# A change to a kernel

A Trainium2 kernel in raw Bass for eight cores. Each change is traced through the code before it is run; then its result is given, and at the end why.

## The inputs

The reference program's inputs, by name, type and shape, before any split over the cores:

~~~text
L0_attn_hidden_states: float32 [1, 1024, 256]
L0_attn_W_qkvz: float32 [256, 12288]
L0_attn_W_ba: float32 [256, 64]
L0_attn_conv_w: float32 [8192, 4]
L0_attn_dt_bias: float32 [32]
L0_attn_A_log: float32 [32]
L0_attn_norm_weight: float32 [128]
L0_attn_W_out: float32 [4096, 256]
L0_ffn_w_router: float32 [256, 16]
L0_ffn_we1: float32 [16, 256, 128]
L0_ffn_we3: float32 [16, 256, 128]
L0_ffn_we2: float32 [16, 128, 256]
L0_ffn_ws1: float32 [256, 512]
L0_ffn_ws3: float32 [256, 512]
L0_ffn_ws2: float32 [512, 256]
L0_c: float32 [1, 256]
L0_wmod: float32 [256, 1536]
~~~

## The kernel

This version passes the check below. Parts that the changes do not touch are left out, as marked.

~~~python
import numpy as np
import concourse.bass as bass
from concourse import mybir
from contextlib import ExitStack
F32 = mybir.dt.float32
F32R = mybir.dt.float32r
ALU = mybir.AluOpType
ACT = mybir.ActivationFunctionType
AX = mybir.AxisListType
CORES = 8
T, D = 1024, 256
C = 128
NC = T // C
OWN = NC - 1
KT = D // 128
NP = 16
# ... lines 17 to 19 left out
TAPS = 4
# ... lines 21 to 23 left out
HB = 64
BB = 16
QB = 2 * BB
NB = C // BB
UG = 8
NU = 2 * NC
# ... lines 30 to 51 stand in the diff
    "acc": (416,),
}
POOL_SLOTS = {
    "split": (90,), "triangle": (149, 164), "roots": (221,), "scale": (449,),
}
SP_SLOTS = {
    "weights": (-60,), "decays": (46,), "gather": (120,), "blocks_in": (126,), "out_weights": (100,),
    "blocks_out": (148,), "scatter": (160,),
}
FIRST = ("gate_rows", "decays_turned", "products_turned", "exps", "decay", "gates", "residual_gates", "softplus", "beta",
# ... lines 62 to 72 stand in the diff
C_ONE = C_MASK + QB
C_N = C_ONE + 1
class Count:
    def __init__(self, sem, per):
        self.sem, self.per, self.passed = sem, per, {}
    def need(self, eng, n, k):
        value = n * self.per + k
        if value > self.passed.get(eng, 0):
            eng.wait_ge(self.sem, value)
            self.passed[eng] = value
def adaln_block(nc, x, valid, w_qkvz, w_ba, conv_w, dt_bias, a_log, norm_w, w_out, w_router, we1, we3, we2,
                ws1, ws3, ws2, c_in, wmod, consts, d_alpha, d_last, d_blocks, d_inverses, out):
    ctx = ExitStack()
    with ctx:
        def sb(name, shape, dtype=F32):
            return ctx.enter_context(nc.sbuf_tensor(name, shape, dtype))
        def sem(name):
            return ctx.enter_context(nc.semaphore(name))
        def counted(name, per):
            return Count(sem(name), per)
        cst = sb("cst", [128, C_N])
# ... lines 94 to 98 left out
        wo = [sb(f"wo{i}", [128, 2, D]) for i in range(3)]
# ... lines 100 to 102 left out
        cq = sb("cq", [128, C])
        kT = [sb(f"kT{i}", [128, NC, C]) for i in range(3)]
        qT = [sb(f"qT{i}", [128, C]) for i in range(3)]
# ... lines 106 to 112 stand in the diff
        km = sb("km", [128, NU, C])
        vp = [sb(f"vp{i}", [128, NC, 2, C]) for i in range(2)]
        nt = [sb(f"nt{i}", [128, BB, BB]) for i in range(2)]
        xg = [sb(f"xg{i}", [128, BB, BB]) for i in range(2)]
        pg = sb("pg", [128, BB, BB])
        xd = sb("xd", [128, NU, QB])
        xt = sb("xt", [128, NU, HB])
        xc = sb("xc", [128, NU, QB])
        yc = sb("yc", [128, NU, HB])
        xf = sb("xf", [128, NU, C])
        xo = sb("xo", [128, 2, C])
        gk = [sb(f"gk{i}", [128, NU, C]) for i in range(2)]
        st = sb("st", [128, 2, C])
        rr = sb("rr", [128, 2, C])
        uu = sb("uu", [128, 2, C])
        o1 = sb("o1", [128, 2, C])
        o2 = sb("o2", [128, 2, C])
        ogt = sb("ogt", [128, 2, C])
        tab = sb("tab", [128, NP, 3, 2, NC])
        nk = [sb(f"nk{i}", [128, 5, NC]) for i in range(3)]
        sj = sb("sj", [128, 2, NC])
        wl = [sb(f"wl{i}", [128, 2, NC]) for i in range(2)]
        half = sb("half", [128, 2, NC])
        ss = sb("ss", [128, 4, 2])
# ... lines 137 to 140 left out
        vld = sb("vld", [128, NC])
        gate = sb("gate", [128, 2, D])
        acc = sb("acc", [128, D])
# ... lines 144 to 150 stand in the diff
            return ap.broadcast_to(shape)
        flags = {}
        def flag(name):
            if name not in flags:
                flags[name] = sem(name)
            return flags[name]
        steps = {}
        def link(eng, name, ins):
            steps[name] = steps.get(name, 0) + 1
# ... lines 160 to 167 left out
        full = {part: counted(f"{part}_filled", len(PE_SLOTS[part])) for part in A_PARTS + I_PARTS}
        k_copied, v0_copied, v1_copied = (counted(f"{w}_copied", 2) for w in ("keys", "first_values", "second_values"))
        qz_done = counted("query_and_gate_copied", 1)
        k_tap = counted("key_tap_added", 2)
        v_tap = [counted(f"value_tap_added{h}", 2) for h in range(2)]
        q_tap = counted("query_tap_added", 2)
        k_conv, q_conv, v_conv = (counted("key_conv", 1), counted("query_conv", 1),
# ... lines 175 to 182 stand in the diff
        rs_ready = counted("roots_ready", 2)
        lt_ready = counted("decay_products_ready", 4)
        kk_copied = counted("key_products_scaled", 4)
# ... lines 186 to 190 left out
        base = counted("substitution_steps", 2 * (BB - 1))
        inverses_stored, xd_in = counted("inverses_in_dram", 16), counted("inverses_placed", 16 * NB)
        turned = counted("blocks_turned", 2)
# ... lines 194 to 210 stand in the diff
            for i, fill in enumerate(fills):
                banks[fill] = ring[i % len(ring)]
                before[fill] = fills[i - len(ring)] if i >= len(ring) else None
# ... lines 214 to 268 left out
        block = ctx.enter_context(nc.Block())
        @block.sync
        def _(sp):
# ... lines 272 to 275 left out
            for i, slot in enumerate((0, 1, 3, 4)):
                sp.dma_start(wmod_sb[:, :, i * D:(i + 1) * D], wm_v[:, :, slot, :]).then_inc(flag("wmod_loaded"), 16)
            sp.dma_start(cst[:, :], consts).then_inc(flag("consts_loaded"), 16)
# ... lines 279 to 282 left out
            for i, slot in enumerate((2, 5)):
                sp.dma_start(wgate_sb[:, :, i * D:(i + 1) * D], wm_v[:, :, slot, :]).then_inc(flag("wgate_loaded"), 16)
            sp.dma_start(nw[:, :], norm_w.unsqueeze(1)).then_inc(flag("nw_loaded"), 16)
            def weights(n):
# ... lines 287 to 294 left out
                sp.dma_start(cw[par][:, 0:1, :], cw_v[:, NP + n:NP + n + 1, :]).then_inc(cw_in[par].sem, 16)
                sp.dma_start(cw[par][:, 1:2, :], cw_v[:, n:n + 1, :]).then_inc(cw_in[par].sem, 16)
                sp.dma_start(cw[par][:, 2:4, :], cw_v[:, 2 * (NP + n):2 * (NP + n) + 2, :]).then_inc(cw_in[par].sem, 16)
            def decays(n):
# ... lines 299 to 302 left out
            def out_weights(n):
                wo_full.need(sp, n - 3, 1)
                sp.dma_start(wo[n % 3][:, :, :], wo_v[:, 2 * n:2 * n + 2, :]).then_inc(wo_in[n % 3].sem, 16)
# ... lines 306 to 321 left out
            def scatter(n):
# ... lines 323 to 327 left out
                for b in range(NB):
                    at = BB * (b % 2)
# ... lines 330 to 351 left out
            sp.dma_start(x_own, x_v[:, OWN, :]).then_inc(flag("own_loaded"), 16)
# ... lines 353 to 362 left out
            v_conv[1].need(sp, NP - 1, 1)
            v_silu[0].need(sp, NP - 1, 1)
            for i in range(2, 4):
                sp.dma_start(e_w3[i], e3[:, i * QE:(i + 1) * QE]).then_inc(flag("w_loaded_experts1"), 16)
            full["vt"].need(sp, NP - 1, 4)
            k_silu.need(sp, NP - 1, 1)
            for h in range(2):
                v_silu[h].need(sp, NP - 1, 1)
            sp.dma_start(s_w1, s1).then_inc(flag("w_loaded_shared"), 16)
# ... lines 372 to 378 stand in the diff
                sp.dma_start(e_w3[i], e3[:, i * QE:(i + 1) * QE]).then_inc(flag("w_loaded_experts0"), 16)
            sp.wait_ge(flag("out_ready"), 1)
            sp.dma_start(out, acc2[:, :]).then_inc(flag("out_stored"), 16)
            sp.wait_ge(flag("out_stored"), 16)
        PE = nc.tensor
        @block.tensor
        def _(pe):
            pe.wait_ge(flag("wmod_loaded"), 64)
            pe.wait_ge(flag("silu_c"), 1)
            for j in range(4):
                for h in range(2):
                    for k in range(KT):
                        at = j * D + 128 * h
# ... lines 392 to 394 left out
            pe.wait_ge(flag("consts_loaded"), 16)
# ... lines 396 to 411 left out
            def fill(n, part, j=0):
                held = before[n, part, j]
                if held is not None:
                    read = drained[held[1]]
                    read.need(pe, held[0], (held[2] + 1) * read.per // full[held[1]].per)
                return bank_of(n, part, j)
# ... lines 418 to 423 left out
            def blocks(b, at, g, lhs, rhs, rows=(0, QB, HB, HB + QB), shift=0):
                for i in range(UG):
                    u = UG * g + i
                    for p in rows:
                        last = PE.matmul(b[p + shift:p + shift + QB, at + QB * i:at + QB * (i + 1)], lhs(u, p), rhs(u, p),
                                         start=True, stop=True)
                return last
            def block(t):
                return lambda u, p: t[p:p + QB, u, 0:QB]
            def turned_block(u, p):
                at = QB if p == HB + QB else 0
                return xt[p:p + QB, u, at:at + QB]
            def part(n, name, j):
                keys, a = kT[n % 3], am[n % 2]
# ... lines 438 to 453 left out
                elif name == "products_turned":
                    pe.wait_ge(flag("products_ready"), 1)
                    pe.wait_ge(flag("gates_stored"), 1)
                    for c in range(NC):
                        last = PE.transpose(bank[6][:, NH * c:NH * (c + 1)], eT[:, c, :], ident[0:NH, 0:NH])
                    last.then_inc(flag("products_turned"), 1)
                elif name in ("k", "v0", "v1"):
                    b = fill(n, name, j)
                    split.need(pe, n, 1)
# ... lines 463 to 474 stand in the diff
                    for i in range(4):
                        c = 4 * j + i
                        last = PE.matmul(b[:, C * i:C * (i + 1)], keys[:, c, :], keys[:, c, :], start=True, stop=True)
                    last.then_inc(full["kk"].sem, 1)
                elif name == "qz":
                    b = fill(n, name)
                    w_in[n % 2].need(pe, n // 2, 16)
                    for k in range(KT):
                        PE.matmul(b[:, 0:QT], wq[n % 2][:, k, QCOL:QCOL + 128], h_own[:, k, :],
# ... lines 484 to 487 left out
                    last.then_inc(full["qz"].sem, 1)
                elif name == "kq":
# ... lines 490 to 493 left out
                    PE.matmul(b[:, C:C + 1], sq_q[:, :], ones, start=True, stop=True).then_inc(full["kq"].sem, 1)
                elif name == "vt":
# ... lines 496 to 501 left out
                    last.then_inc(full["vt"].sem, 1)
                elif name == "y0":
# ... lines 504 to 508 left out
                    blocks(b, 0, j, lambda u, p: a[p:p + QB, u, p:p + QB], block(xc)).then_inc(
                        full["y0"].sem, 1)
                elif name == "kt":
# ... lines 512 to 514 left out
                    last.then_inc(full["kt"].sem, 1)
                elif name == "u0":
                    b = fill(n, name, j)
                    yc_ready.need(pe, n, j + 1)
                    blocks(b, 0, j, block(xd), block(yc)).then_inc(
                        full["u0"].sem, 1)
                elif name == "y1":
                    b = fill(n, name, j)
                    xc_added.need(pe, n, j + 1)
                    blocks(b, 0, j, lambda u, p: a[p:p + QB, u, p + QB:p + 2 * QB], block(xc), (0, HB), QB).then_inc(
                        full["y1"].sem, 1)
                elif name == "u1":
# ... lines 527 to 561 stand in the diff
                                         start=True, stop=True)
                    last.then_inc(full["xo"].sem, 1)
                elif name == "gr":
                    c = j
                    for h in range(2):
                        if c:
                            r_ready.need(pe, n, 2 * (c - 1) + h + 1)
                        else:
# ... lines 570 to 587 stand in the diff
                    acc_done.need(pe, n - 1, 1)
                    for h in range(2):
                        last = PE.matmul(OB[:, 256 + C * h:256 + C * (h + 1)], qT[n % 3][:, :], st[:, h, :],
                                         start=True, stop=True)
                    last.then_inc(qs_full.sem, 1)
                elif name == "pu":
                    xo_done.need(pe, n, 1)
                    ogt_ready.need(pe, n - 1, 1)
                    acc_done.need(pe, n - 1, 1)
                    for h in range(2):
                        r_ready.need(pe, n, 2 * (OWN - 1) + h + 1)
# ... lines 599 to 605 stand in the diff
                elif name == "wo":
# ... lines 607 to 613 stand in the diff
            pe.wait_ge(flag("rows_normed1"), 1)
            for k in range(KT):
                last = PE.transpose(bank[0][:, 128 * k:128 * (k + 1)], x2[:, 128 * k:128 * (k + 1)], ident)
# ... lines 617 to 619 left out
            for k in range(KT):
                last = PE.matmul(bank[1][:, 0:NE], h2[:, k, :], wr_sb[:, k, :], start=(k == 0), stop=(k == KT - 1))
# ... lines 622 to 635 left out
            def down(t):
# ... lines 637 to 639 left out
                PE.matmul(bank[6 + t % 2][:, 0:D], gT[:, t % 4, :], expert(t)[2], start=True, stop=True).then_inc(
# ... lines 641 to 647 left out
        def _(act):
            A = nc.scalar.activation
            act.wait_ge(flag("c_loaded"), 16)
            A(scT, cT, ACT.Silu).then_inc(flag("silu_c"), 1)
            act.wait_ge(flag("mods_stored"), 1)
            for c in range(NC):
                act.wait_ge(flag("rows_turned0"), KT * (c // 4) + 1)
                A(hT[:, 0, C * c:C * (c + 1)], bank[c // 4][:, C * (c % 4):C * (c % 4 + 1)], ACT.Identity,
                  bias=shift[:, 0, c:c + 1], scale=modc[:, 2:3]).then_inc(flag("hT_ready0"), 1)
            act.wait_ge(flag("hT_ready0"), NC)
            A(h_hi[:, 0, :], hT[:, 0, :], ACT.Copy).then_inc(flag("h_rounded"), 1)
            act.wait_ge(flag("hT_ready1"), NC)
            A(h_own[:, :, :], hT[:, :, T - QT:T], ACT.Copy).then_inc(flag("h_split"), 1)
            def group(g):
                return slice(UG * g, UG * (g + 1))
            def units(b, at, p, size, w):
                return b[p:p + size, at:at + UG * w].rearrange("p (u c) -> p u c", u=UG)
            def filled(n, name, j=0):
                full[name].need(act, n, j + 1)
                return bank_of(n, name, j)
            def part(n, name, j):
                if name == "exps":
                    act.wait_ge(flag("neg_abs_ready"), 1)
                    A(tmp[2], tmp[1], ACT.Exp).then_inc(flag("exp_ready"), 1)
                    act.wait_ge(flag("gates_loaded"), 32)
                    A(tmp[6][:, 0:NH], alg, ACT.Exp).then_inc(flag("exp_ready"), 1)
                    act.wait_ge(flag("b_copied"), 1)
                    A(tmp[7], tmp[5], ACT.Exp, scale=-1.0).then_inc(flag("exp_ready"), 1)
                elif name == "decay":
                    act.wait_ge(flag("g_ready"), 1)
                    A(tmp[3], tmp[4], ACT.Exp, scale=-1.0).then_inc(flag("alpha_ready"), 1)
                elif name == "round":
# ... lines 680 to 683 left out
                    A(w_hi[:, :, :], wq[n % 2][:, :, KCOL:ZCOL], ACT.Copy).then_inc(hi_ready.sem, 1)
                elif name in ("k", "v0", "v1"):
# ... lines 686 to 693 left out
                    b = filled(n, name, j)[:, :]
                    A(xpad[t][:, 3 + 512 * j:3 + 512 * (j + 1)], b, ACT.Copy)
                    A(cacc[t][:, 512 * j:512 * (j + 1)], b, ACT.Copy,
                      scale=cw[n % 2][:, tap, TAPS - 1:TAPS]).then_inc(copied.sem, 1)
                elif name == "k_silu":
# ... lines 699 to 713 stand in the diff
                        c = 4 * q + i
                        last = A(am[n % 2][:, NC * h + c, :], b[:, C * i:C * (i + 1)], ACT.Copy, scale=sj[:, h, c:c + 1])
                    last.then_inc(kk_copied.sem, 1)
                elif name == "qz":
                    b = filled(n, name)
                    q_conv.need(act, n - 1, 1)
                    q_silu.need(act, n - 1, 1)
                    A(xq[:, :], b[:, 0:QT], ACT.Copy)
                    A(cq[:, :], b[:, TAPS - 1:QT], ACT.Copy, scale=cw[n % 2][:, 1, TAPS - 1:TAPS])
                    o2_ready.need(act, n - 3, 1)
                    A(sz[n % 3][:, :, :].rearrange("p a b -> p (a b)"), b[:, 256:512], ACT.Silu).then_inc(qz_done.sem, 1)
                elif name == "q_silu":
                    qs_full.need(act, n - 3, 1)
                    q_conv.need(act, n, 1)
                    A(qT[n % 3][:, :], cq[:, :], ACT.Silu).then_inc(q_silu.sem, 1)
                elif name == "q_square":
                    q_silu.need(act, n, 1)
                    full["kq"].need(act, n - 1, 1)
                    A(sq_q[:, :], qT[n % 3][:, :], ACT.Square).then_inc(sqq_ready.sem, 1)
                elif name in ("v0_silu", "v1_silu"):
# ... lines 734 to 736 left out
                    A(vT[:, h, :], cacc[1 + h][:, :], ACT.Silu).then_inc(v_silu[h].sem, 1)
                elif name == "vt":
# ... lines 739 to 743 left out
                    for i in range(2):
                        c = 2 * j + i
                        last = A(vp[n % 2][:, c, :, :].rearrange("p a b -> p (a b)"), b[:, 256 * i:256 * (i + 1)], ACT.Copy,
                                 scale=nk[n % 3][:, 3, c:c + 1])
# ... lines 748 to 758 left out
                elif name == "xf":
# ... lines 760 to 764 left out
                    last.then_inc(xf_copied.sem, 1)
                elif name == "y1":
                    b = filled(n, name, j)
                    for p in (QB, HB + QB):
                        last = A(yc[p:p + QB, group(j), 0:QB], units(b, 0, p, QB, QB), ACT.Copy, scale=-1.0)
                    last.then_inc(y1_done.sem, 1)
                elif name == "p":
                    b = filled(n, "u1", j)
                    for p in (QB, HB + QB):
# ... lines 774 to 785 stand in the diff
                    units_in = len(history(j))
                    A(gk[n % 2][:, 4 * j:4 * j + units_in, :].rearrange("p a b -> p (a b)"), b[:, 0:C * units_in],
                      ACT.Copy).then_inc(g_done.sem, 1)
                elif name == "xo":
                    pu_full.need(act, n - 1, 1)
                    b = filled(n, name)
                    A(xo[:, :, :].rearrange("p a b -> p (a b)"), b[:, 0:2 * C], ACT.Copy).then_inc(xo_done.sem, 1)
                elif name == "o1":
                    pu_full.need(act, n, 1)
                    o2_ready.need(act, n - 1, 1)
                    A(o1[:, :, :].rearrange("p a b -> p (a b)"), OB[:, 0:256], ACT.Copy).then_inc(pu_copied.sem, 1)
                elif name == "squares":
                    o2_ready.need(act, n, 1)
                    f_step.need(act, n - 1, 1)
                    ss_ready.need(act, n - 1, 2)
# ... lines 801 to 812 stand in the diff
                    act.wait_ge(flag("nw_ready"), 1)
                    A(ogt[:, :, :].rearrange("p a b -> p (a b)"), OB[:, 0:256], ACT.Copy, scale=nw[:, :]).then_inc(
                        ogt_ready.sem, 1)
# ... lines 816 to 818 left out
            for k in range(KT):
                A(h2[:, k, :], bank[0][:, 128 * k:128 * (k + 1)], ACT.Identity, bias=modc[:, 4 + k:5 + k],
                  scale=modc[:, 6 + k:7 + k]).then_inc(flag("h2_ready"), 1)
            act.wait_ge(flag("logits_shifted"), 1)
            A(pv[:, 0:NE], lg, ACT.Exp).then_inc(flag("exp_logits"), 1)
            for t in range(NT):
# ... lines 825 to 827 left out
                A(sg[:, t % 4, :], bank[2 + t % 4][:, 0:128], ACT.Silu).then_inc(flag("silu_ready"), 1)
        V = nc.vector
        @block.vector
        def _(dve):
# ... lines 832 to 868 left out
            for c in range(NC):
                dve.wait_ge(flag("rows_turned0"), KT * (c // 4) + 2)
                V.tensor_scalar(hT[:, 1, C * c:C * (c + 1)], bank[2 + c // 4][:, C * (c % 4):C * (c % 4 + 1)], modc[:, 3:4],
                                shift[:, 1, c:c + 1], ALU.mult, ALU.add).then_inc(flag("hT_ready1"), 1)
# ... lines 873 to 889 left out
            def decay_products(n, q):
                al_in.need(dve, n, 16)
                d = lt[:, 4 * q:4 * q + 4, :].rearrange("p a b -> p (a b)")
                V.tensor_tensor_scan(d, d, cst[:, C_ID:C_ID + 512], 0.0, ALU.mult, ALU.add).then_inc(lt_ready.sem, 1)
            def group(g):
                return slice(UG * g, UG * (g + 1))
            def filled(n, name, j=0):
                full[name].need(dve, n, j + 1)
                return bank_of(n, name, j)
            def part(n, name, j):
                norms, taps = nk[n % 3], cw[n % 2]
# ... lines 901 to 954 left out
                elif name == "tables":
# ... lines 956 to 960 left out
                    V.tensor_copy(table(1), lastb.rearrange("p (g r c) -> p g r c", g=NP, r=2)).then_inc(
                        flag("tables_ready"), 1)
                    dve.wait_ge(flag("tables_ready"), 1)
                    dve.wait_ge(flag("consts_loaded"), 16)
                elif name == "k_conv":
                    k_copied.need(dve, n, 2)
                    cw_in[n % 2].need(dve, n // 2, 48)
                    if j:
                        k_tap.need(dve, n, j)
# ... lines 970 to 983 stand in the diff
                        kk_copied.need(dve, n - 1, 4)
                        wl_ready.need(dve, n - 1, 1)
                        amq_ready.need(dve, n - 1, 1)
                        if n == 0:
                            dve.wait_ge(flag("beta_stored"), 1)
                        V.tensor_tensor(sj[:, :, :], tab[:, n, 2, :, :], bc(norms[:, 2:3, :], [128, 2, NC]),
                                        ALU.mult).then_inc(sj_ready.sem, 1)
                elif name == "decays":
# ... lines 992 to 998 left out
                elif name in ("v0_conv", "v1_conv"):
# ... lines 1000 to 1004 left out
                    V.scalar_tensor_tensor(out=cacc[1 + h][:, :], in0=xpad[1 + h][:, j:j + T],
                                           scalar=taps[:, 2 + h, j:j + 1], in1=cacc[1 + h][:, :], op0=ALU.mult,
                                           op1=ALU.add).then_inc((v_tap[h] if j < TAPS - 2 else v_conv[h]).sem, 1)
                elif name == "q_conv":
# ... lines 1009 to 1012 left out
                    V.scalar_tensor_tensor(out=cq[:, :], in0=xq[:, j:j + C], scalar=taps[:, 1, j:j + 1], in1=cq[:, :],
                                           op0=ALU.mult, op1=ALU.add).then_inc((q_tap if j < TAPS - 2 else q_conv).sem, 1)
                elif name == "kq":
                    b = filled(n, name)
                    full["xo"].need(dve, n - 3, 1)
                    V.tensor_scalar(norms[:, 1, 0:1], b[:, C:C + 1], 1e-6, float(C), ALU.add, ALU.mult).then_inc(
                        nq_ready.sem, 1)
# ... lines 1020 to 1023 left out
                elif name == "substitute":
                    block, inverse = nt[n % 2], xg[n % 2]
                    if j == 0:
                        blocks_in.need(dve, n, 16)
                        inverses_stored.need(dve, n - 2, 16)
                        V.tensor_scalar(inverse[:, :, :], block[:, :, :], -1.0, None, ALU.mult).then_inc(base.sem, 1)
# ... lines 1030 to 1032 left out
                    for i in ((1, 2, 3, 4), (5, 6, 7, 8), (9, 10, 11, 12, 13, 14))[j]:
                        rest = [128, i, BB - 1 - i]
                        base.need(dve, n, 2 * i)
                        V.tensor_tensor(pg[:, 0:i, i + 1:BB], bc(inverse[:, 0:i, i:i + 1], rest),
                                        bc(block[:, i:i + 1, i + 1:BB], rest), ALU.mult).then_inc(base.sem, 1)
# ... lines 1038 to 1040 left out
                elif name == "turn":
                    xd_in.need(dve, n, xd_in.per)
                    xf_copied.need(dve, n - 1, j + 1)
                    full["y1"].need(dve, n - 1, j + 1)
                    V.transpose(xc[:, group(j), :], xd[:, group(j), :]).then_inc(turned.sem, 1)
# ... lines 1046 to 1052 stand in the diff
                                    ALU.mult).then_inc(yc_ready.sem, 1)
                elif name == "u0":
                    b = filled(n, name, j)
                    V.tensor_tensor(xc[:, group(j), :], b[:, 0:UG * QB].rearrange("p (u c) -> p u c", u=UG),
# ... lines 1057 to 1063 stand in the diff
                    V.transpose(xt[HB + QB:C, group(j), QB:HB], xc[HB + QB:C, group(j), :]).then_inc(xt_turned.sem, 1)
                elif name == "r":
                    c = j + 1
# ... lines 1067 to 1082 stand in the diff
                            last = V.tensor_copy(st[:, h, :], add)
                        else:
                            last = V.scalar_tensor_tensor(out=st[:, h, :], in0=st[:, h, :], scalar=tab[:, n, 1, h, c:c + 1],
                                                          in1=add, op0=ALU.mult, op1=ALU.add)
                        last.then_inc(st_ready.sem, 1)
                elif name == "o1":
                    pu_copied.need(dve, n, 1)
                    qs_full.need(dve, n, 1)
                    for h in range(2):
                        last = V.scalar_tensor_tensor(out=o1[:, h, :], in0=OB[:, 256 + C * h:256 + C * (h + 1)],
                                                      scalar=tab[:, n, 0, h, OWN:OWN + 1], in1=o1[:, h, :],
                                                      op0=ALU.mult, op1=ALU.subtract)
                    last.then_inc(o1_ready.sem, 1)
# ... lines 1096 to 1107 stand in the diff
            dve.wait_ge(flag("own_loaded"), 16)
            then(V.tensor_tensor(acc[:, :], acc[:, :], gate[:, 0, :], ALU.mult))
            then(V.tensor_tensor(acc[:, :], acc[:, :], x_own[:, :], ALU.add))
            then(V.bn_stats(stat[:, 0, :], acc[:, :]))
# ... lines 1112 to 1114 left out
            V.tensor_scalar(x2, acc[:, :], mv[:, 0, 0:1], rstd[:, 0:1], ALU.subtract, ALU.mult).then_inc(
# ... lines 1116 to 1118 left out
            V.tensor_tensor(lg, bank[1][:, 0:NE], bc(row, [128, NE]), ALU.subtract).then_inc(flag("logits_shifted"), 1)
# ... lines 1120 to 1135 left out
            for t in range(NT + 2):
                if t < NT:
# ... lines 1138 to 1141 left out
                    V.tensor_tensor(gT[:, t % 4, :], bank[2 + t % 4][:, 128:256], sg[:, t % 4, :], ALU.mult).then_inc(
                        flag("hidden_ready"), 1)
                if t >= 2:
# ... lines 1145 to 1147 left out
                    V.scalar_tensor_tensor(out=acc2[:, :], in0=bank[6 + t % 2][:, 0:D], scalar=cwt[:, t - 2:t - 1],
                                           in1=acc2[:, :], op0=ALU.mult, op1=ALU.add).then_inc(flag("down_added"), 1)
            dve.wait_ge(flag("down_added"), NT)
            then(V.tensor_tensor(acc2[:, :], acc2[:, :], gate[:, 1, :], ALU.mult))
            V.tensor_tensor(acc2[:, :], acc2[:, :], acc[:, :], ALU.add).then_inc(flag("out_ready"), 1)
        @block.gpsimd
        def _(pool):
# ... lines 1155 to 1162 left out
            def part(n, name, j):
                norms = nk[n % 3]
# ... lines 1165 to 1168 left out
                elif name == "triangle":
                    lt_ready.need(pool, n, 4)
                    kk_copied.need(pool, n, 2 * j + 2)
                    own = am[n % 2][:, :, :].rearrange("p (h c) i -> p h c i", h=2)[:, :, 4 * j:4 * j + 4, :]
# ... lines 1173 to 1179 stand in the diff
                elif name == "scale":
# ... lines 1181 to 1187 stand in the diff
                    f_step.need(pool, n, 2)
                    P.tensor_scalar(t3, t2, nk[n % 3][:, 4, 0:1], None, ALU.mult).then_inc(f_step.sem, 1)
            for n, name, j in order(POOL_SLOTS):
# ... lines 1191 to 1195 left out
def constants():
    c = np.zeros((128, C_N), np.float32)
    c[:, C_ID:C_ID + 512] = np.tile(np.eye(128), (1, 4))
# ... lines 1199 to 1215 left out
    args.append(nc.dram_tensor("decays", (NH, NC, C), F32, kind="Internal").ap())
# ... lines 1217 to 1229 left out
~~~

## The check

Each version is built for the chip and then run in the instruction-level simulator with its race detector on. The run must end, and the outputs must be finite and agree with the reference within bounds. A version can fail by a data race, a semaphore race, a deadlock, NaN or inf, wrong values, a read of memory that it has not written, or a refusal by the build. The simulator fills memory that was never written with NaN and refuses most reads of bytes that still belong to an earlier tile.

## Change 1, to the kernel above

~~~diff
--- before.py
+++ after.py
@@ -30,22 +30,20 @@
 SLOTS = 100
 PE_SLOTS = {
     "gate_rows": (66,), "decays_turned": (66,), "products_turned": (105,), "k": (43, 44), "v0": (70, 74),
-    "nk": (97,), "kk": (102, 120), "v1": (122, 133), "qz": (142,), "kq": (156,), "vt": (175, 178, 179, 184),
-    "y0": (206, 213), "kt": (218, 230), "u0": (221, 224), "y1": (229, 238), "u1": (241, 254), "z": (256, 263),
-    "t": (265, 280), "g": (275, 281, 285, 297), "xo": (304,), "gr": (300, 316, 328, 336, 342, 362, 374),
+    "kk": (102, 120), "v1": (122, 133), "qz": (142,), "kq": (156,), "vt": (175, 178, 179, 184),
+    "y0": (206, 213), "kt": (218, 230), "u0": (221, 224), "y1": (229, 238), "u1": (241, 254), "z0": (256,), "zt": (265,), "t1": (280,), "g": (275, 281, 285, 297), "xo": (304,), "gr": (300, 316, 328, 336, 342, 362, 374),
     "ks": (309, 320, 333, 338, 344, 368, 375), "qs": (376,), "pu": (379,), "ot": (414,), "wo": (426,),
 }
 ACT_SLOTS = {
     "exps": (-56,), "decay": (63,), "round": (32,), "k": (50, 60), "v0": (73, 83), "k_silu": (92,),
-    "k_square": (94,), "kk": (109, 114, 117, 120), "v1": (122, 130), "qz": (147,), "q_silu": (149,),
+    "kk": (109, 114, 117, 120), "v1": (122, 130), "qz": (147,), "q_silu": (149,),
     "v0_silu": (132,), "q_square": (149,), "v1_silu": (173,), "vt": (185, 188, 190, 201),
-    "kt": (217, 221, 234, 239), "xf": (224, 249), "y1": (230, 248), "p": (242, 253), "z": (255, 274),
-    "t": (273, 292), "g": (285, 296, 300, 303), "xo": (309,), "o1": (390,), "squares": (398,), "o3": (402,),
+    "kt": (217, 221, 234, 239), "xf": (224, 249), "y1": (230, 248), "p": (242, 253), "z0": (255,), "zt": (273,), "t1": (292,), "g": (285, 296, 300, 303), "xo": (309,), "o1": (390,), "squares": (398,),
     "ogt": (412,),
 }
 DVE_SLOTS = {
     "gates": (-40,), "residual_gates": (71,), "softplus": (26, 28, 46), "beta": (12,), "products": (73,),
-    "tables": (123,), "k_conv": (74, 85, 85), "nk": (98, 100, 100), "decays": (90, 92, 95, 95), "wl": (129,),
+    "tables": (123,), "k_conv": (74, 85, 85), "diag": (103, 121), "nk": (122, 122), "decays": (90, 92, 95, 95), "wl": (129,),
     "v0_conv": (99, 104, 109), "v1_conv": (133, 135, 145), "q_conv": (141, 143, 148), "kq": (157,),
     "substitute": (151, 154, 166), "turn": (196, 196), "y0": (201, 209), "u0": (209, 214), "turn_again": (214, 224),
     "st": (298, 302, 312, 319, 335, 356, 369), "r": (301, 309, 315, 328, 354, 361, 380), "o1": (388,), "o2": (395,),
@@ -62,11 +60,12 @@
          "products", "tables")
 def order(slots):
     parts = [(n * SLOTS + at, n, i, name, j) for n in range(NP) for i, (name, ats) in enumerate(slots.items())
-             if n == 0 or name not in FIRST for j, at in enumerate(ats)]
+             if "@" not in name and (n == 0 or name not in FIRST)
+             for j, at in enumerate(slots.get(f"{name}@{n}", ats))]
     return [(n, name, j) for _, n, _, name, j in sorted(parts)]
 def history(j):
     return [u for u in range(4 * j, 4 * j + 4) if u % NC != OWN]
-A_PARTS, I_PARTS = ("k", "v0", "nk", "kk", "v1", "qz", "kq", "vt"), ("y0", "kt", "u0", "y1", "u1", "z", "t", "g", "xo")
+A_PARTS, I_PARTS = ("k", "v0", "kk", "v1", "qz", "kq", "vt"), ("y0", "kt", "u0", "y1", "u1", "z0", "zt", "t1", "g", "xo")
 A_BANKS, I_BANKS = 2, 3
 C_ID = 0
 C_MASK = C_ID + 4 * 128
@@ -106,7 +105,7 @@
         vT = sb("vT", [128, 2, T])
         sq_q = sb("sq_q", [128, C])
         sz = [sb(f"sz{i}", [128, 2, C]) for i in range(3)]
-        sq_k = sb("sq_k", [128, NC, C])
+        dg = sb("dg", [128, 4, C])
         lt = sb("lt", [128, NU, C])
         am = [sb(f"am{i}", [128, NU, C]) for i in range(2)]
         amq = [sb(f"amq{i}", [128, 2, C]) for i in range(3)]
@@ -144,7 +143,7 @@
         acc2 = kT[2][:, 0:2, :].rearrange("p a b -> p (a b)")
         x_own = kT[2][:, 2:4, :].rearrange("p a b -> p (a b)")
         bank = [ctx.enter_context(nc.psum_tensor(f"bank{i}", [128, 512], F32)) for i in range(8)]
-        A_RING, I_RING, KSB, GRB, OB = bank[0:2], bank[2:5], bank[5], bank[6], bank[7]
+        A_RING, I_RING, STEP, OB = bank[0:2], bank[2:5], bank[5:7], bank[7]
         ident = cst[:, C_ID:C_ID + 128]
         ones = cst[:, C_ONE:C_ONE + 1]
         def bc(ap, shape):
@@ -175,8 +174,9 @@
                                   [counted(f"value_conv{h}", 1) for h in range(2)])
         k_silu, q_silu = counted("key_silu", 1), counted("query_silu", 1)
         v_silu = [counted(f"value_silu{h}", 1) for h in range(2)]
-        sqk_ready, sqq_ready = counted("key_squares", 1), counted("query_squares", 1)
-        nk_ready, nq_ready = counted("key_norms", 1), counted("query_norm", 1)
+        sqq_ready = counted("query_squares", 1)
+        dg_ready = counted("diagonal_masked", 2)
+        nk_ready, nq_ready = counted("key_norms", 2), counted("query_norm", 1)
         inv_norm = counted("inverse_norms_ready", 1)
         sj_ready = counted("key_factors_ready", 1)
         wl_ready = counted("key_scales_ready", 1)
@@ -194,17 +194,18 @@
         yc_ready, xc_added, xt_turned, xf_copied = (counted(w, 2) for w in (
             "level0_product", "level0_added", "level0_turned", "level0_copied"))
         y1_done, p_done = counted("level1_product", 2), counted("level1_added", 2)
-        z_done, t_done, g_done, xo_done = (counted("last_product", 2), counted("last_added", 2), counted("g_copied", 4),
-                                           counted("own_inverse_turned", 1))
+        z0_done, zt_done, t1_done = (counted(w, 1) for w in ("first_last_product", "both_last_products", "second_added"))
+        g_done, xo_done = counted("g_copied", 4), counted("own_inverse_turned", 1)
         ks_full, r_ready = counted("key_state_full", 2 * OWN), counted("r_ready", 2 * OWN)
         gr_full, st_ready = counted("state_step_full", 2 * OWN), counted("state_ready", 2 * OWN)
         qs_full, pu_full, pu_copied = (counted(w, 1) for w in ("query_state_full", "query_u_full", "query_u_copied"))
-        o1_ready, o2_ready, o3_ready, og_full, ogt_ready, wo_full, acc_done = (counted(w, 1) for w in (
-            "o1_ready", "o2_ready", "o3_ready", "o_turned", "o_turned_copied", "out_full", "out_added"))
+        o1_ready, o2_ready, og_full, ogt_ready, wo_full, acc_done = (counted(w, 1) for w in (
+            "o1_ready", "o2_ready", "o_turned", "o_turned_copied", "out_full", "out_added"))
+        acc_half = counted("first_half_added", 1)
         ss_ready, f_step = counted("square_sums", 2), counted("scale_steps", 3)
-        drained = {"k": k_copied, "v0": v0_copied, "nk": nk_ready, "kk": kk_copied, "v1": v1_copied, "qz": qz_done,
+        drained = {"k": k_copied, "v0": v0_copied, "kk": kk_copied, "v1": v1_copied, "qz": qz_done,
                    "kq": amq_ready, "vt": vp_done, "y0": yc_ready, "kt": km_done, "u0": xc_added, "y1": y1_done,
-                   "u1": p_done, "z": z_done, "t": t_done, "g": g_done, "xo": xo_done}
+                   "u1": p_done, "z0": z0_done, "zt": zt_done, "t1": t1_done, "g": g_done, "xo": xo_done}
         banks, before = {}, {}
         for parts, ring in ((A_PARTS, A_RING), (I_PARTS, I_RING)):
             fills = [fill for fill in order(PE_SLOTS) if fill[1] in parts]
@@ -372,7 +373,7 @@
             sp.dma_start(s_w3, s3).then_inc(flag("w_loaded_shared"), 16)
             sp.dma_start(s_w2, ws2.rearrange("(s h) d -> h s d", h=128)).then_inc(flag("w_loaded_shared"), 16)
             for i in range(2):
-                full["z"].need(sp, NP - 2 + i, 2)
+                full["zt"].need(sp, NP - 2 + i, 1)
                 sp.dma_start(e_w2[i], e2[:, i * HE:(i + 1) * HE]).then_inc(flag(f"w_loaded_experts{i}"), 16)
             full["g"].need(sp, NP - 1, 4)
             for i in range(2):
@@ -463,12 +464,6 @@
                     if n == 0:
                         pe.wait_ge(flag("h_split"), 2)
                     project(b, {"k": KCOL, "v0": VCOL, "v1": VCOL + 128}[name], j).then_inc(full[name].sem, 1)
-                elif name == "nk":
-                    b = fill(n, name)
-                    sqk_ready.need(pe, n, 1)
-                    for c in range(NC):
-                        last = PE.matmul(b[:, c:c + 1], sq_k[:, c, :], ones, start=True, stop=True)
-                    last.then_inc(full["nk"].sem, 1)
                 elif name == "kk":
                     b = fill(n, name, j)
                     k_silu.need(pe, n, 1)
@@ -527,35 +522,42 @@
                     b = fill(n, name, j)
                     y1_done.need(pe, n, j + 1)
                     xt_turned.need(pe, n, j + 1)
-                    blocks(b, 0, j, turned_block, block(yc), (QB, HB + QB))
-                    blocks(b, 256, j, block(yc), turned_block, (HB + QB,), -QB).then_inc(full["u1"].sem, 1)
-                elif name == "z":
-                    b = fill(n, name, j)
-                    p_done.need(pe, n, j + 1)
-                    xf_copied.need(pe, n, j + 1)
                     for i in range(UG):
-                        u = UG * j + i
-                        last = PE.matmul(b[HB:C, HB * i:HB * (i + 1)], a[0:HB, u, HB:C], xf[0:HB, u, 0:HB],
-                                         start=True, stop=True)
-                    last.then_inc(full["z"].sem, 1)
-                elif name == "t":
-                    b = fill(n, name, j)
-                    z_done.need(pe, n, j + 1)
+                        u, at = UG * j + i, QB * i
+                        for p in (QB, HB + QB):
+                            PE.matmul(b[p:p + QB, at:at + QB], turned_block(u, p), block(yc)(u, p), start=True, stop=True)
+                        last = PE.matmul(b[HB:HB + QB, 256 + at:256 + at + QB], block(yc)(u, HB + QB),
+                                         turned_block(u, HB + QB), start=True, stop=True)
+                    last.then_inc(full["u1"].sem, 1)
+                elif name in ("z0", "zt", "t1"):
+                    b = fill(n, name)
+                    zs = {"z0": 0, "zt": 1}.get(name)
+                    ts = {"zt": 0, "t1": 1}.get(name)
+                    if zs is not None:
+                        p_done.need(pe, n, zs + 1)
+                        xf_copied.need(pe, n, zs + 1)
+                    if ts is not None:
+                        (z0_done, zt_done)[ts].need(pe, n, 1)
+                    rows = slice(0, HB) if name == "zt" else slice(HB, C)
                     for i in range(UG):
-                        u = UG * j + i
-                        last = PE.matmul(b[HB:C, HB * i:HB * (i + 1)], xt[HB:C, u, :], yc[HB:C, u, :],
-                                         start=True, stop=True)
-                    last.then_inc(full["t"].sem, 1)
+                        cols = slice(HB * i, HB * (i + 1))
+                        if zs is not None:
+                            u = UG * zs + i
+                            last = PE.matmul(b[HB:C, cols], a[0:HB, u, HB:C], xf[0:HB, u, 0:HB], start=True, stop=True)
+                        if ts is not None:
+                            u = UG * ts + i
+                            last = PE.matmul(b[rows, cols], xt[HB:C, u, :], yc[HB:C, u, :], start=True, stop=True)
+                    last.then_inc(full[name].sem, 1)
                 elif name == "g":
                     b = fill(n, name, j)
                     km_done.need(pe, n, 4)
-                    t_done.need(pe, n, j // 2 + 1)
+                    (zt_done, t1_done)[j // 2].need(pe, n, 1)
                     for u in history(j):
                         last = PE.matmul(b[:, C * (u % 4):C * (u % 4 + 1)], xf[:, u, :], km[:, u, :], start=True, stop=True)
                     last.then_inc(full["g"].sem, 1)
                 elif name == "xo":
                     b = fill(n, name)
-                    t_done.need(pe, n, 2)
+                    t1_done.need(pe, n, 1)
                     amq_ready.need(pe, n, 1)
                     for h in range(2):
                         last = PE.matmul(b[:, C * h:C * (h + 1)], xf[:, NC * h + OWN, :], amq[n % 3][:, h, :],
@@ -570,18 +572,16 @@
                             g_done.need(pe, n, 2 * h + 1)
                             vp_done.need(pe, n, 1)
                             if h == 0:
-                                st_ready.need(pe, n - 1, 2 * OWN)
+                                r_ready.need(pe, n - 1, 2 * OWN)
                         if c == 4 and h == 0:
                             g_done.need(pe, n, 4)
-                        PE.matmul(GRB[:, C * h:C * (h + 1)], gk[n % 2][:, NC * h + c, :],
+                        PE.matmul(STEP[h][:, C:2 * C], gk[n % 2][:, NC * h + c, :],
                                   rr[:, h, :] if c else vp[n % 2][:, c, h, :], start=True, stop=True).then_inc(gr_full.sem, 1)
                 elif name == "ks":
                     c = j + 1
-                    if c == 1:
-                        r_ready.need(pe, n - 1, 2 * OWN)
                     for h in range(2):
                         st_ready.need(pe, n, 2 * (c - 1) + h + 1)
-                        PE.matmul(KSB[:, C * h:C * (h + 1)], keys[:, c, :], st[:, h, :], start=True, stop=True).then_inc(
+                        PE.matmul(STEP[h][:, 0:C], keys[:, c, :], st[:, h, :], start=True, stop=True).then_inc(
                             ks_full.sem, 1)
                 elif name == "qs":
                     st_ready.need(pe, n, 2 * OWN)
@@ -599,7 +599,7 @@
                         last = PE.matmul(OB[:, C * h:C * (h + 1)], xo[:, h, :], rr[:, h, :], start=True, stop=True)
                     last.then_inc(pu_full.sem, 1)
                 elif name == "ot":
-                    o3_ready.need(pe, n, 1)
+                    o2_ready.need(pe, n, 1)
                     for h in range(2):
                         last = PE.transpose(OB[:, C * h:C * (h + 1)], o2[:, h, :], ident)
                     last.then_inc(og_full.sem, 1)
@@ -607,7 +607,7 @@
                     ogt_ready.need(pe, n, 1)
                     wo_in[n % 3].need(pe, n // 3, 16)
                     for h in range(2):
-                        last = PE.matmul(OB[:, 256:512], ogt[:, h, :], wo[n % 3][:, h, :], start=(h == 0), stop=(h == 1))
+                        last = PE.matmul(OB[:, D * h:D * (h + 1)], ogt[:, h, :], wo[n % 3][:, h, :], start=True, stop=True)
                     last.then_inc(wo_full.sem, 1)
             for n, name, j in order(PE_SLOTS):
                 part(n, name, j)
@@ -699,15 +699,11 @@
                     ks_full.need(act, n - 3, 2 * OWN)
                     k_conv.need(act, n, 1)
                     A(kT[n % 3][:, :, :].rearrange("p a b -> p (a b)"), cacc[0][:, :], ACT.Silu).then_inc(k_silu.sem, 1)
-                elif name == "k_square":
-                    k_silu.need(act, n, 1)
-                    full["nk"].need(act, n - 1, 1)
-                    A(sq_k[:, :, :], kT[n % 3][:, :, :], ACT.Square).then_inc(sqk_ready.sem, 1)
                 elif name == "kk":
                     sj_ready.need(act, n, 1)
                     if n == 1:
                         act.wait_ge(flag("gate_rows"), 1)
-                    full["z"].need(act, n - 2, 2)
+                    full["zt"].need(act, n - 2, 1)
                     q, h = j // 2, j % 2
                     b = filled(n, name, q)
                     for i in range(4):
@@ -774,12 +770,15 @@
                         A(xf[p:p + QB, group(j), p - QB:p], units(b, 0, p, QB, QB), ACT.Copy)
                     xt_turned.need(act, n, j + 1)
                     A(xt[HB:HB + QB, group(j), QB:HB], units(b, 256, HB, QB, QB), ACT.Copy).then_inc(p_done.sem, 1)
-                elif name == "z":
-                    b = filled(n, name, j)
-                    A(yc[HB:C, group(j), :], units(b, 0, HB, HB, HB), ACT.Copy, scale=-1.0).then_inc(z_done.sem, 1)
-                elif name == "t":
-                    b = filled(n, name, j)
-                    A(xf[HB:C, group(j), 0:HB], units(b, 0, HB, HB, HB), ACT.Copy).then_inc(t_done.sem, 1)
+                elif name in ("z0", "zt", "t1"):
+                    b = filled(n, name)
+                    if name != "t1":
+                        g = group(0 if name == "z0" else 1)
+                        last = A(yc[HB:C, g, :], units(b, 0, HB, HB, HB), ACT.Copy, scale=-1.0)
+                    if name != "z0":
+                        g = group(0 if name == "zt" else 1)
+                        last = A(xf[HB:C, g, 0:HB], units(b, 0, 0 if name == "zt" else HB, HB, HB), ACT.Copy)
+                    last.then_inc({"z0": z0_done, "zt": zt_done, "t1": t1_done}[name].sem, 1)
                 elif name == "g":
                     gr_full.need(act, n - 2, 2 * OWN)
                     b = filled(n, name, j)
@@ -801,12 +800,6 @@
                     for h in range(2):
                         A(uu[:, h, :], o2[:, h, :], ACT.Square, scale=nk[n % 3][:, 4, 0:1],
                           accum_out=ss[:, 0, h:h + 1]).then_inc(ss_ready.sem, 1)
-                elif name == "o3":
-                    f_step.need(act, n, 3)
-                    ss_ready.need(act, n, 2)
-                    for h in range(2):
-                        last = A(o2[:, h, :], o2[:, h, :], ACT.Copy, scale=ss[:, 3, h:h + 1])
-                    last.then_inc(o3_ready.sem, 1)
                 elif name == "ogt":
                     og_full.need(act, n, 1)
                     wo_full.need(act, n - 1, 1)
@@ -970,14 +963,20 @@
                     V.scalar_tensor_tensor(out=cacc[0][:, :], in0=xpad[0][:, j:j + T], scalar=taps[:, 0, j:j + 1],
                                            in1=cacc[0][:, :], op0=ALU.mult, op1=ALU.add).then_inc(
                                                (k_tap if j < TAPS - 2 else k_conv).sem, 1)
+                elif name == "diag":
+                    b = filled(n, "kk", j)
+                    if n == 0 and j == 0:
+                        dve.wait_ge(flag("consts_loaded"), 16)
+                    if j == 0:
+                        f_step.need(dve, n - 3, 3)
+                        rs_ready.need(dve, n - 3, 1)
+                    V.scalar_tensor_tensor(out=dg[:, :, :].rearrange("p a b -> p (a b)"), in0=b[:, :], scalar=1e-6,
+                                           in1=cst[:, C_ID:C_ID + 512], op0=ALU.add, op1=ALU.mult).then_inc(dg_ready.sem, 1)
+                    dg_ready.need(dve, n, j + 1)
+                    V.tensor_reduce(norms[:, 0, 4 * j:4 * j + 4], dg[:, :, :], AX.X, ALU.add).then_inc(nk_ready.sem, 1)
                 elif name == "nk":
                     if j == 0:
-                        b = filled(n, name)
-                        o3_ready.need(dve, n - 3, 1)
-                        rs_ready.need(dve, n - 3, 1)
-                        V.tensor_scalar(norms[:, 0, :], b[:, 0:NC], 1e-6, None, ALU.add).then_inc(nk_ready.sem, 1)
-                    elif j == 1:
-                        nk_ready.need(dve, n, 1)
+                        nk_ready.need(dve, n, 2)
                         V.reciprocal(norms[:, 2, :], norms[:, 0, :]).then_inc(inv_norm.sem, 1)
                     else:
                         inv_norm.need(dve, n, 1)
@@ -1046,7 +1045,7 @@
                 elif name == "y0":
                     if n == 0:
                         dve.wait_ge(flag("gates_stored"), 1)
-                    full["t"].need(dve, n - 1, j + 1)
+                    full[("zt", "t1")[j]].need(dve, n - 1, 1)
                     b = filled(n, name, j)
                     V.tensor_tensor(yc[:, group(j), 0:QB], b[:, 0:UG * QB].rearrange("p (u c) -> p u c", u=UG),
                                     bc(cst[:, C_MASK:C_MASK + QB].unsqueeze(1), [128, UG, QB]),
@@ -1057,7 +1056,7 @@
                                     xc[:, group(j), :], ALU.add).then_inc(xc_added.sem, 1)
                 elif name == "turn_again":
                     xc_added.need(dve, n, j + 1)
-                    full["t"].need(dve, n - 1, j + 1)
+                    full[("zt", "t1")[j]].need(dve, n - 1, 1)
                     if n == 0 and j == 0:
                         V.memset(xt[HB + QB:C, :, 0:QB], 0.0)
                     V.transpose(xt[0:HB + QB, group(j), 0:QB], xc[0:HB + QB, group(j), :])
@@ -1067,16 +1066,16 @@
                     if c == 1:
                         vp_done.need(dve, n, 4)
                         pu_full.need(dve, n - 1, 1)
-                    ks_full.need(dve, n, 2 * c)
-                    for h in range(2):
-                        V.scalar_tensor_tensor(out=rr[:, h, :], in0=KSB[:, C * h:C * (h + 1)],
+                    for h in range(2):
+                        ks_full.need(dve, n, 2 * (c - 1) + h + 1)
+                        V.scalar_tensor_tensor(out=rr[:, h, :], in0=STEP[h][:, 0:C],
                                                scalar=tab[:, n, 0, h, c:c + 1], in1=vp[n % 2][:, c, h, :],
                                                op0=ALU.mult, op1=ALU.add).then_inc(r_ready.sem, 1)
                 elif name == "st":
                     c = j
-                    gr_full.need(dve, n, 2 * c + 2)
-                    for h in range(2):
-                        add = GRB[:, C * h:C * (h + 1)]
+                    for h in range(2):
+                        gr_full.need(dve, n, 2 * c + h + 1)
+                        add = STEP[h][:, C:2 * C]
                         if c == 0:
                             if h == 0:
                                 qs_full.need(dve, n - 1, 1)
@@ -1096,12 +1095,20 @@
                 elif name == "o2":
                     o1_ready.need(dve, n, 1)
                     og_full.need(dve, n - 1, 1)
+                    ss_ready.need(dve, n - 1, 2)
                     qz_done.need(dve, n, 1)
                     V.tensor_tensor(o2[:, :, :], o1[:, :, :], sz[n % 3][:, :, :], ALU.mult).then_inc(o2_ready.sem, 1)
                 elif name == "acc":
                     wo_full.need(dve, n, 1)
-                    acc_done.need(dve, n - 1, 1)
-                    V.tensor_tensor(acc[:, :], OB[:, 256:512], acc[:, :], ALU.add).then_inc(acc_done.sem, 1)
+                    f_step.need(dve, n, 3)
+                    for h in range(2):
+                        if h:
+                            acc_half.need(dve, n, 1)
+                        else:
+                            acc_done.need(dve, n - 1, 1)
+                        V.scalar_tensor_tensor(out=acc[:, :], in0=OB[:, D * h:D * (h + 1)], scalar=ss[:, 3, h:h + 1],
+                                               in1=acc[:, :], op0=ALU.mult, op1=ALU.add).then_inc(
+                                                   (acc_done if h else acc_half).sem, 1)
             for n, name, j in order(DVE_SLOTS):
                 part(n, name, j)
             acc_done.need(dve, NP - 1, 1)
@@ -1173,7 +1180,7 @@
                     decay = lt[:, :, :].rearrange("p (h c) i -> p h c i", h=2)[:, :, 4 * j:4 * j + 4, :]
                     P.tensor_tensor(own, own, decay, ALU.mult).then_inc(am_ready.sem, 1)
                 elif name == "roots":
-                    nk_ready.need(pool, n, 1)
+                    nk_ready.need(pool, n, 2)
                     nq_ready.need(pool, n, 1)
                     P.tensor_tensor(norms[:, 3, :], norms[:, 0, :], half[:, 0, :], ALU.pow).then_inc(rs_ready.sem, 1)
                     P.tensor_tensor(norms[:, 4, 0:1], norms[:, 1, 0:1], half[:, 1, 0:1], ALU.pow).then_inc(rs_ready.sem, 1)
@@ -1181,7 +1188,7 @@
                     total, t1, t2, t3 = (ss[:, k, :] for k in range(4))
                     ss_ready.need(pool, n, 2)
                     rs_ready.need(pool, n, 2)
-                    o3_ready.need(pool, n - 1, 1)
+                    acc_done.need(pool, n - 1, 1)
                     P.tensor_scalar(t1, total, 1.0 / C, 1e-6, ALU.mult, ALU.add).then_inc(f_step.sem, 1)
                     f_step.need(pool, n, 1)
                     P.tensor_tensor(t2, t1, half[:, 1, 0:2], ALU.pow).then_inc(f_step.sem, 1)
~~~

### Trace

1. The diff, in order.
 - Slot tables: PE drops `nk` and splits `z`/`t` into `z0` 256, `zt` 265, `t1` 280. ACT drops `k_square` and `o3`. DVE adds `diag` (103, 121) and moves `nk` from (98, 100, 100) to (122, 122).
 - `order` accepts `name@n` keys; the part lists change.
 - `sq_k` [128, 8, 128] becomes `dg` [128, 4, 128], so SBUF shrinks.
 - Banks 5 and 6 become `STEP[h]`, with ks in columns 0:128 and gr in 128:256.
 - New semaphores include `dg_ready`, `z0_done`, `zt_done`, `t1_done` and `acc_half`; `nk_ready` counts 2.
 - SP waits on `zt`.
 - PE: `nk` goes, u1 is interleaved, z/t merge, gr/ks are rebanked, ot waits on `o2_ready`, and wo fills both halves of `OB`.
 - ACT: `k_square` and `o3` go, and the z/t copies merge.
 - DVE: `diag` reads the kk bank; nk, y0, turn_again, r, st, o2 and acc change.
 - Pool: roots waits for 2, scale waits on `acc_done`.

2. The `order` change. Do any `@` keys exist? The tables are printed in full between the diff and the listing, and none has one. Each part is therefore issued at `n * SLOTS + at` with SLOTS = 100.

3. `STEP` banks. Can PE write a bank while DVE reads it? Trip c=0: gr h0 writes bank 5, gr h1 bank 6; st h0 waits `gr_full` 1. ks c=1 h0 waits `st_ready` 1 before writing bank 5, while DVE may be reading bank 6. r h0 waits `ks_full` 1; gr c=1 h0 waits `r_ready` 1. A middle trip, c=4 h1: gr waits `r_ready` 2·3+1+1 = 8, the last DVE read of bank 6. Last: r c=7 makes `r_ready` 14, and the next head's first gr waits `r_ready.need(pe, n - 1, 2 * OWN)`. The Trainium skill's PSUM page makes two engines on one bank and quadrant an error even at different columns; the per-half waits keep every pair apart.

4. Merged z/t. In `zt`, z writes rows 64:128 from partitions 0:64 and t writes rows 0:64 from partitions 64:128. These are different quadrants of one bank, so the two row tiles do not meet there. ACT reads rows 64:128 for yc group 1 and rows 0:64 for xf group 0, matching. `t1` uses rows 64:128, and its copy uses HB. `z0_done` precedes t of group 0, `zt_done` precedes t of group 1. The u1 interleave writes quadrants 1, 3 and 2 from row tiles 1, 3 and 3; again distinct between row tiles.

5. `diag` legality and lifetime. It has one PSUM input and one SBUF input, fp32 out to SBUF: legal. The second trip rewrites `dg` after the first reduce; between them `v0_conv` at 109 waits on `v_tap` for `v0_conv` at 104, which stands behind that reduce. Does anything overwrite the kk bank before `diag` has read it? v1 j=0 takes kk j=0's bank and waits `kk_copied` (0+1)·4//2 = 2; ACT's kk waits `sj_ready`, which follows nk, which waits `nk_ready` 2. Both diagonal reads thus precede the overwrite, and ACT's reads follow DVE's. The data are safe, but ACT's first kk now waits on both diags.

6. `OB`. wo writes 0:256 after `ogt_ready`, so ogt has read it; columns 256:512 were read by DVE o1, which precedes o2 and ot. qs and pu of the next head wait `acc_done`. Both matmuls use start=True on disjoint columns and accumulate nothing later. The `ss[:, 3]` row read by acc is guarded by `f_step` 3, and its rewrite by `acc_done.need(pool, n - 1, 1)`.

7. Wait cycles around the first head that overlaps three others, n = 3. Absolute slots:
 - DVE: `diag`(3,0) 403, `acc`(0) 416, `diag`(3,1) 421, `nk`(3) 422 and 422.
 - ACT: `kk`(3,0) 409, `ogt`(0) 412, `kk`(3,1) 414.
 - PE: `kk`(3) 402 and 420, `ot`(0) 414, `v1`(3,0) 422, `wo`(0) 426.

 First `diag`(3,0): it waits `f_step.need(dve, n - 3, 3)`, Pool's scale(0) at 449. That needs `ss_ready` from ACT squares(0) at 398, which needs DVE o2(0) at 395. Before scale(0), Pool has split(3) at 390 and roots(2) at 421, whose kq(2) input comes from DVE at 357. Of these waits only that of `diag`(3,0), at 403 for 449, points forward.

8. Does `acc`(0) pass at DVE slot 416? It waits `wo_full.need(dve, n, 1)`, value 1, raised only by PE's wo(0). wo(0) begins `ogt_ready.need(pe, n, 1)`, value 1, raised only by ACT's ogt(0) at 412. On ACT, kk(3,0) at 409 stands in front, and it opens with `sj_ready.need(act, n, 1)`, value 4. `sj_ready` is incremented in one place, the else branch of DVE `nk`; its fourth increment is nk(3, 1) at slot 422, behind `acc`(0) at 416 on the same queue. The loop is: DVE acc(0) → PE wo(0) → ACT ogt(0) → ACT kk(3,0) → DVE nk(3) → DVE acc(0).

9. Could some earlier value release it? Heads 0, 1 and 2 give `sj_ready` 3, short of 4. ACT cannot skip kk: the waits are issued in its stream in the sorted order, and the skill's PSUM page calls ScalarE's and VectorE's queues strict FIFO. Before the change nk's last part stood at 400, ahead of acc at 416, so `sj_ready` reached 4 first; moving it to 122 puts it behind.

10. A second ring has the same root: PE's v1(3,0) at 422 waits `kk_copied` for head 3, which needs ACT kk(3,0), and it stands before wo(0) at 426, which acc(0) awaits. Even with ogt freed, PE would be stuck.

11. Weighing. Bank sharing, merged products and accumulator halves close on printed waits; the mask's `dg` needs the `v_tap` wait in the left-out lines of `v0_conv`. The ring of step 8 depends only on program order and semaphore values, so it arises on every schedule, at head 3 of 16, before any output. The expected end is a stop with DVE at acc(0), ACT at kk(3,0) and PE at or before v1(3,0), each waiting for ever.

Verdict before the run: it deadlocks (chance of passing: 3 in 100).

### Result

The version deadlocked.

~~~text
DeadlockException: Deadlock detected!
simulate(): machine quiescent with 50 timeline(s) still parked — deadlock:
  core 0 I-10836: parked on SemWait { wait: SyncWait { sync_type: semaphore, id: 119, ant_name: Some("u0_filled"), wait_mode: sem_ge_imm, wait_value: Some(2), wait_reg: None }, receive_overhead_ns: 7 }
  core 0 I-1083: parked on SemWait { wait: SyncWait { sync_type: semaphore, id: 152, ant_name: Some("key_products_scaled"), wait_mode: sem_ge_imm, wait_value: Some(6), wait_reg: None }, receive_overhead_ns: 29 }
[cut]
~~~

## Trying a fix

The first line waits for `u0_filled` 2: DVE `u0`(0, 1), slot 214. The second waits for `key_products_scaled` 6 = 1·4 + 2: PE `v1`(1, 0), slot 222, or Pool `triangle`(1, 0), which asks the same value. The rest is cut. PE `u0`(0, 1), slot 224, stands behind that `v1`; the count needs ACT `kk`(1), hence `sj_ready` 2, raised by DVE `nk`(1, 1) at 222, behind `u0`(0, 1). So step 8's slip, `"nk": (122, 122)`, already bites at head 1. The same slip rings with `st` 312 against `gr` 328, and with `acc` 416. Delaying one PE fill leaves the others. `nk` must return to slot 100, so `diag` and both PE `kk` fills move before it, PE `kk` ahead of `gr` 300. The adjacent `diag` parts get a wait before `dg` is rewritten.

~~~diff
--- before.py
+++ after.py
@@ -31,5 +31,5 @@
 PE_SLOTS = {
     "gate_rows": (66,), "decays_turned": (66,), "products_turned": (105,), "k": (43, 44), "v0": (70, 74),
-    "kk": (102, 120), "v1": (122, 133), "qz": (142,), "kq": (156,), "vt": (175, 178, 179, 184),
+    "kk": (98, 98), "v1": (122, 133), "qz": (142,), "kq": (156,), "vt": (175, 178, 179, 184),
     "y0": (206, 213), "kt": (218, 230), "u0": (221, 224), "y1": (229, 238), "u1": (241, 254), "z0": (256,), "zt": (265,), "t1": (280,), "g": (275, 281, 285, 297), "xo": (304,), "gr": (300, 316, 328, 336, 342, 362, 374),
     "ks": (309, 320, 333, 338, 344, 368, 375), "qs": (376,), "pu": (379,), "ot": (414,), "wo": (426,),
@@ -44,5 +44,5 @@
 DVE_SLOTS = {
     "gates": (-40,), "residual_gates": (71,), "softplus": (26, 28, 46), "beta": (12,), "products": (73,),
-    "tables": (123,), "k_conv": (74, 85, 85), "diag": (103, 121), "nk": (122, 122), "decays": (90, 92, 95, 95), "wl": (129,),
+    "tables": (123,), "k_conv": (74, 85, 85), "diag": (98, 100), "nk": (100, 100), "decays": (90, 92, 95, 95), "wl": (129,),
     "v0_conv": (99, 104, 109), "v1_conv": (133, 135, 145), "q_conv": (141, 143, 148), "kq": (157,),
     "substitute": (151, 154, 166), "turn": (196, 196), "y0": (201, 209), "u0": (209, 214), "turn_again": (214, 224),
@@ -971,4 +971,5 @@
                         f_step.need(dve, n - 3, 3)
                         rs_ready.need(dve, n - 3, 1)
+                    nk_ready.need(dve, n, j)
                     V.scalar_tensor_tensor(out=dg[:, :, :].rearrange("p a b -> p (a b)"), in0=b[:, :], scalar=1e-6,
                                            in1=cst[:, C_ID:C_ID + 512], op0=ALU.add, op1=ALU.mult).then_inc(dg_ready.sem, 1)
~~~

`sj_ready` now rises before DVE reaches `r` 301, `y0` 201 or `acc` 416, so ACT `kk` frees both banks for `v1`. The fill order in the A ring is unchanged. PE `kk` at 98 needs ACT `vt` of the head before, at 201, whose printed waits do not need PE's later slots. `diag` waits for Pool `scale` at 449, which sorts before `triangle` of head 3. A left-out wait, or a race hidden so far in the new `STEP` or `OB` code, remains the risk. Chance of passing: 80 in 100.

The patched version passed the check.

The pass confirms that the ring is gone. The patch cures it and keeps the change; it gives up the later placing of `nk`, and it moves both PE `kk` fills from 102 and 120, where they stood before the change too, to 98. "`nk` must return to slot 100" is stronger than the rings named: `u0` 214, `st` 312 and `acc` 416 ask only that `nk` stand before slot 112. "The adjacent `diag` parts" is false: `v0_conv` at 99 sorts between 98 and 100. The added `nk_ready` wait was not tested alone, so its need is not shown. The forecast rested in part on left-out lines, such as those of ACT `vt`. The patched version was not run on a chip.

## Why change 1 failed

The rule comes from the code: each engine issues its parts in the order of `order`, and a wait blocks everything behind it. Before the change, PE's `nk` at 97 fed DVE's `nk` at 98 to 100, ahead of these waits. A chip would be harmed too: the same semaphores and program order hang it. The skill's PSUM page calls ScalarE and VectorE strict FIFO, and TensorE pulls only LDWEIGHTS ahead.

The trace in hindsight. The trace's verdict was right. Steps 8 and 10 found the root, `nk` moved too late on DVE, but followed it at head 3; the reported ring closes at head 1 through DVE `u0`(0,1), not `acc`(0).

Step 9, "Heads 0, 1 and 2 give `sj_ready` 3": the run stops before `nk`(1,1), so it gives 1.

Step 11, "at head 3 of 16" and "a stop with DVE at acc(0)": head 1, with DVE at `u0`(0,1). By the same ring ACT stands at `kk`(1,0), not at `kk`(3,0).

Step 7 started from head 3 and so skipped the earlier ring. The ring of step 8 also stands in the failing code, but the run never reaches it. The patched version lacks it: `nk`(3) is at 400, before `acc`(0) at 416. Step 10's ring goes with it. The deadlock did not settle steps 3 to 6; the patched version's pass reports no fault in the lines that they cover.

To carry over. When slots of a software-pipelined schedule move a producer later on one in-order engine, list every part it now stands behind and trace each one's waits through the other engines, starting at the first pair of overlapping heads.
